# A change to a kernel

A Trainium2 kernel in Tile for eight cores. Each change is traced through the code before it is run; then its result is given, and at the end why.

## The inputs

From the reference program:

~~~python
kernel_name = 'mk_flamingo_gated_d2_seqx_r8_ec521e'
~~~

The reference program's inputs, by name, type and shape, before any split over the cores:

~~~text
x: bfloat16 [8, 128, 256]
fside_S2_0: bfloat16 [128]
ctx_2048: bfloat16 [8, 128, 256]
g_xattn: bfloat16 [2]
g_ffn: bfloat16 [2]
L0_xattn_k: bfloat16 [16, 256]
L0_ffn_router_w: bfloat16 [256, 8]
L0_ffn_gate_w: bfloat16 [8, 256, 256]
L0_ffn_up_w: bfloat16 [8, 256, 256]
L0_ffn_down_w: bfloat16 [8, 256, 256]
L0_ffn_shared_gate_w: bfloat16 [256, 256]
L0_ffn_shared_up_w: bfloat16 [256, 256]
L0_ffn_shared_down_w: bfloat16 [256, 256]
L1_xattn_ssm_kernel: bfloat16 [16, 256]
L1_xattn_D: bfloat16 [16]
L1_ffn_gate_w: bfloat16 [64, 256]
L1_ffn_gu_w: bfloat16 [64, 128, 256]
L1_ffn_dp_w: bfloat16 [64, 256, 64]
L1_ffn_sh_gate_w: bfloat16 [64, 256]
L1_ffn_sh_up_w: bfloat16 [64, 256]
L1_ffn_sh_down_w: bfloat16 [256, 64]
L1_ffn_sh_gate1_w: bfloat16 [1, 256]
~~~

## The kernel

This version passes the check below.

~~~python
from contextlib import ExitStack
import concourse.bass as bass
from concourse import mybir
f32 = mybir.dt.float32
bf = mybir.dt.bfloat16
i32 = mybir.dt.int32
A = mybir.AluOpType
AF = mybir.ActivationFunctionType
X_AX = mybir.AxisListType.X
CORES = ("core_a", "core_b", "hbm")
def input_shard_spec():
    return {
        "x": (None, CORES, None),
        "ctx_2048": (None, CORES, None),
        "fside_S2_0": (CORES,),
        "L0_xattn_k": (CORES, None),
        "L1_xattn_ssm_kernel": (CORES, None),
        "L1_xattn_D": (CORES,),
        "L1_ffn_gu_w": (CORES, None, None),
        "L1_ffn_dp_w": (CORES, None, None),
    }
def ap(t, off, dims):
    return bass.AP(tensor=t.tensor, offset=t.offset + off, ap=[list(t.ap[0])] + dims)
def kernel(tc, ins, outs):
    nc = tc.nc
    V, S, PE, G, SP = nc.vector, nc.scalar, nc.tensor, nc.gpsimd, nc.sync
    out = outs[0]
    ALL = [list(range(8))]
    with tc.sbuf_pool(name="sb", bufs=1) as p, \
         tc.sbuf_pool(name="wk", bufs=3) as wk, \
         tc.psum_pool(name="ptp", bufs=2) as ptp, \
         tc.psum_pool(name="pmm", bufs=5) as pmm, \
         tc.psum_pool(name="pac", bufs=1) as pac, \
         tc.tile_pool(name="dr", bufs=1, space=bass.MemoryType.DRAM) as dr, \
         tc.manual_schedule():
        def sb(shape, dt, name):
            return p.tile(shape, dt, name=name)
        def tpb(name):
            return ptp.tile([128, 1024], bf, name=name, tag="tp")
        def mm(name):
            return pmm.tile([128, 512], f32, name=name, tag="mm")
        xb = sb([128, 256], bf, "xb")
        cb = sb([128, 256], bf, "cb")
        kp = dr.tile([4, 384], bf, name="kp")
        zz = sb([4, 128], bf, "zz")
        wz = sb([128, 256], bf, "wz")
        dum = sb([128, 1], f32, "dum")
        gun = sb([128, 8, 256], bf, "gun")
        Ib = sb([128, 128], bf, "Ib")
        I32 = sb([128, 128], f32, "I32")
        gg = sb([128, 4], bf, "gg")
        skb = sb([16, 1], bf, "skb")
        Db = sb([128, 2], bf, "Db")
        R16 = sb([16, 8, 16], bf, "R16")
        Blk = sb([128, 16, 8], f32, "Blk")
        J = sb([128, 128], bf, "J")
        tg = sb([128, 4], f32, "tg")
        TT = sb([128, 4, 256], bf, "TT")
        V.memset(zz[:], 0.0)
        V.memset(wz[:], 0.0)
        V.memset(Ib[:], 0.0)
        V.memset(I32[:], 0.0)
        V.memset(dum[:], 0.0)
        V.memset(R16[:], 0.0)
        V.memset(Blk[:], 1.0)
        mh = sb([128, 1], f32, "mh")
        V.memset(mh[:], -0.5)
        E1 = sb([128, 8, 128], bf, "E1")
        V.memset(E1[:], 0.0)
        st0, st2 = sb([128, 9], f32, "st0"), sb([128, 9], f32, "st2")
        st1, st3 = sb([128, 15], f32, "st1"), sb([128, 15], f32, "st3")
        for st, n in ((st0, 6), (st1, 12), (st2, 6), (st3, 12)):
            V.memset(st[:, n:n + 2], 0.0)
            V.memset(st[:, n + 2:n + 3], 256e-5)
        SP.dma_start(out=xb[:], in_=ins["x"][:].rearrange("b d l -> (b d) l"))
        S.dma_start(out=kp[0:2, 128:384], in_=ins["L0_xattn_k"][:])
        G.dma_start(out=kp[:, 0:128], in_=zz[:])
        SP.dma_start(out=cb[:], in_=ins["ctx_2048"][:].rearrange("b d l -> (b d) l"))
        S.dma_start(out=kp[2:4, 128:384], in_=ins["L1_xattn_ssm_kernel"][:])
        SP.dma_start(out=gun[:, 0:4], in_=ins["L1_ffn_gu_w"][0:4].rearrange("e r h -> r e h"))
        S.activation(dum[:], dum[:], AF.Silu)
        kpa = kp[:]
        def load_tt(t):
            SP.dma_start(out=TT[:, 2 * t:2 * t + 2], in_=bass.AP(tensor=kpa.tensor, offset=kpa.offset + 1 + 768 * t,
                                                                 ap=[[1, 128], [384, 2], [1, 256]]))
        load_tt(0)
        for idt in (Ib, I32):
            G.affine_select(out=idt[:], in_=idt[:], pattern=[[-1, 128]], compare_op=A.not_equal, fill=1.0,
                            base=0, channel_multiplier=1)
        G.dma_start(out=skb[:], in_=ins["fside_S2_0"][:].rearrange("(d o) -> d o", o=1))
        G.affine_select(out=R16[:], in_=R16[:], pattern=[[0, 8], [1, 16]], compare_op=A.not_equal, fill=1.0,
                        base=0, channel_multiplier=-1)
        G.affine_select(out=Blk[:], in_=Blk[:], pattern=[[-8, 16], [0, 8]], compare_op=A.is_ge, fill=0.0,
                        base=0, channel_multiplier=1)
        G.affine_select(out=Blk[:], in_=Blk[:], pattern=[[8, 16], [0, 8]], compare_op=A.is_ge, fill=0.0,
                        base=7, channel_multiplier=-1)
        SP.dma_start(out=gun[:, 4:8], in_=ins["L1_ffn_gu_w"][4:8].rearrange("e r h -> r e h"))
        load_tt(1)
        SP.dma_start(out=gg[:, 0:2], in_=ins["g_xattn"][:].partition_broadcast(128))
        dpn = sb([128, 2, 8, 64], bf, "dpn")
        for ht in range(2):
            SP.dma_start(out=dpn[:, ht], in_=ins["L1_ffn_dp_w"][:, ht * 128:(ht + 1) * 128, :].rearrange("e h i -> h e i"))
        SP.dma_start(out=gg[:, 2:4], in_=ins["g_ffn"][:].partition_broadcast(128))
        SP.dma_start(out=Db[:], in_=ins["L1_xattn_D"][:].partition_broadcast(128))
        rw0 = sb([128, 2, 8], bf, "rw0")
        SP.dma_start(out=rw0[:], in_=ins["L0_ffn_router_w"][:].rearrange("(k p) e -> p k e", p=128))
        W0 = sb([128, 2, 9, 2, 256], bf, "W0")
        DW = sb([128, 2, 9, 256], bf, "DW")
        for gi, nm in enumerate(("L0_ffn_shared_gate_w", "L0_ffn_shared_up_w")):
            SP.dma_start(out=W0[:, :, 8, gi, :], in_=ins[nm][:].rearrange("(k p) f -> p k f", p=128))
        for eh in range(2):
            es = slice(eh * 4, eh * 4 + 4)
            for kt in range(2):
                for gi, nm in enumerate(("L0_ffn_gate_w", "L0_ffn_up_w")):
                    SP.dma_start(out=W0[:, kt, es, gi, :], in_=ins[nm][es, kt * 128:(kt + 1) * 128, :].rearrange("e p f -> p e f"))
        SP.dma_start(out=DW[:, :, 8, :], in_=ins["L0_ffn_shared_down_w"][:].rearrange("(k p) f -> p k f", p=128))
        for eh in range(2):
            es = slice(eh * 4, eh * 4 + 4)
            for kt in range(2):
                SP.dma_start(out=DW[:, kt, es, :], in_=ins["L0_ffn_down_w"][es, kt * 128:(kt + 1) * 128, :].rearrange("e p f -> p e f"))
        sgn = sb([128, 256], bf, "sgn")
        gwn = sb([65, 256], bf, "gwn")
        sdn = sb([128, 2, 128], bf, "sdn")
        V.memset(sdn[:, :, 0:64], 0.0)
        SP.dma_start(out=sgn[0:64], in_=ins["L1_ffn_sh_gate_w"][:])
        SP.dma_start(out=sgn[64:128], in_=ins["L1_ffn_sh_up_w"][:])
        SP.dma_start(out=gwn[0:64], in_=ins["L1_ffn_gate_w"][:])
        SP.dma_start(out=gwn[64:65], in_=ins["L1_ffn_sh_gate1_w"][:])
        SP.dma_start(out=sdn[:, :, 64:128], in_=ins["L1_ffn_sh_down_w"][:].rearrange("(k p) i -> p k i", p=128))
        def warm(n, rhs, out_ap):
            for _ in range(n):
                PE.matmul(out_ap, lhsT=wz[:, 0:128], rhs=rhs, start=True, stop=True)
        def rstd_pow(mv, tag):
            y = sb([128, 1], f32, "rs" + tag)
            G.tensor_tensor(y[:], mv[:, 1:2], mh[:], A.pow)
            return y
        def run(*fs):
            for f in fs:
                f()
        skp = pac.tile([128, 512], f32, name="skp", tag="ac")
        wm = mm("wm0")
        warm(13, wz[:], wm[:, 0:256])
        mv0 = sb([128, 2], f32, "mv0")
        V.bn_stats(st0[:, 0:6], xb[:])
        V.bn_aggr(mv0[:], st0[:])
        xba, cba = xb[:], cb[:]
        vr = sb([128, 256], f32, "vr")
        cr = sb([128, 256], bf, "cr")
        cs = sb([128, 256], f32, "cs")
        rs0 = rstd_pow(mv0, "0")
        for m in range(2):
            h = slice(m * 128, (m + 1) * 128)
            V.tensor_copy(cr[:, h], ap(cba, 127 + 128 * m, [[-1, 128]]))
            V.tensor_scalar(vr[:, h], ap(xba, 127 + 128 * m, [[-1, 128]]), mv0[:, 0:1], None, A.subtract)
        G.tensor_tensor(cs[:], cb[:], rs0[:, 0:1].to_broadcast([128, 256]), A.mult)
        vT = [mm("vT0"), mm("vT1")]
        ctp = tpb("ctp")
        cT = sb([128, 2, 128], bf, "cT")
        PE.transpose(ctp[:, 0:128], cr[:, 0:128], Ib[:])
        S.copy(cT[:, 0], ctp[:, 0:128])
        PE.transpose(vT[0][:, 0:128], vr[:, 0:128], I32[:])
        PE.transpose(ctp[:, 128:256], cr[:, 128:256], Ib[:])
        S.copy(cT[:, 1], ctp[:, 128:256])
        PE.transpose(vT[1][:, 0:128], vr[:, 128:256], I32[:])
        PE.matmul(skp[:, 256:257], lhsT=R16[:].rearrange("d b e -> d (b e)"), rhs=skb[:], start=True, stop=True)
        csp = mm("csp")
        for m in range(2):
            PE.transpose(csp[:, m * 128:(m + 1) * 128], cs[:, m * 128:(m + 1) * 128], I32[:])
        tps_a = tpb("wta")
        def wta(es):
            for e in es:
                for kt in range(2):
                    o = (e * 2 + kt) * 128
                    PE.transpose(tps_a[:, o:o + 128], gun[:, e, kt * 128:(kt + 1) * 128], Ib[:])
        wta((0, 1))
        vc = sb([128, 256], f32, "vc")
        G.tensor_tensor(vc[:], vr[:], cr[:], A.mult)
        T0 = sb([128, 2, 256], f32, "T0")
        cN = sb([128, 2, 128], f32, "cN")
        sk = sb([128, 1], f32, "sk")
        SM = sb([128, 128], f32, "SM")
        S.activation(sk[:], skp[:, 256:257], AF.Copy, scale=rs0[:, 0:1])
        for hh in range(2):
            S.copy(T0[:, hh, 0:128], TT[:, hh, 0:128])
        xg = sb([128, 256], f32, "xg")
        xr = sb([128, 256], f32, "xr")
        cTa, cNa = cT[:], cN[:]
        def colb(t, off, order):
            return ap(t, off, [[1, 8], [0, 8], [16, 8]] if order == "i" else [[0, 8], [1, 8], [16, 8]])
        ijb = lambda t: t.rearrange("p (i j b) -> p i j b", i=8, j=8)
        P, PH, PL = {}, {}, {}
        for m, hh in ((0, 0), (0, 1), (1, 0), (1, 1)):
            P[m, hh] = sb([128, 512], f32, f"P{m}{hh}")
            V.tensor_tensor(ijb(P[m, hh][:]), colb(vT[m][:], hh * 8, "i"), colb(cTa, m * 128 + hh * 8, "j"), A.mult)
        def split(k):
            PH[k] = sb([128, 512], bf, f"PH{k[0]}{k[1]}")
            PL[k] = sb([128, 512], bf, f"PL{k[0]}{k[1]}")
            S.copy(PH[k][:], P[k][:])
            G.tensor_tensor(PL[k][:], P[k][:], PH[k][:], A.subtract)
        attT = sb([128, 2, 128], f32, "attT")
        aTa = attT[:]
        Y, Z = {}, {}
        for hh in range(2):
            Y[0, hh] = mm(f"Y0{hh}")
        PE.matmul(Y[0, 0][:], lhsT=T0[:, 0, 0:128], rhs=P[0, 0][:], start=True, stop=True)
        PE.matmul(Y[0, 1][:], lhsT=T0[:, 1, 0:128], rhs=P[0, 1][:], start=True, stop=True)
        split((0, 1))
        S.copy(cN[:].rearrange("p a b -> p (a b)"), csp[:, 0:256])
        S.copy(T0[:, 0, 128:256], TT[:, 0, 128:256])
        split((1, 0))
        split((1, 1))
        S.activation(SM[:], Blk[:].rearrange("p a b -> p (a b)"), AF.Copy, scale=sk[:, 0:1])
        S.activation(tg[:, 0:2], gg[:, 0:2], AF.Tanh)
        for hh in range(2):
            Y[1, hh] = mm(f"Y1{hh}")
        PE.matmul(Y[1, 0][:], lhsT=T0[:, 0, 128:256], rhs=P[0, 0][:], start=True, stop=False)
        PE.matmul(Y[1, 0][:], lhsT=TT[:, 0, 0:128], rhs=PH[1, 0][:], start=False, stop=False)
        PE.matmul(skp[:, 0:256], lhsT=SM[:], rhs=vc[:], start=True, stop=True)
        PE.matmul(Y[1, 0][:], lhsT=TT[:, 0, 0:128], rhs=PL[1, 0][:], start=False, stop=True)
        PE.matmul(Y[1, 1][:], lhsT=TT[:, 1, 128:256], rhs=PH[0, 1][:], start=True, stop=False)
        PE.matmul(Y[1, 1][:], lhsT=TT[:, 1, 128:256], rhs=PL[0, 1][:], start=False, stop=False)
        PE.matmul(Y[1, 1][:], lhsT=TT[:, 1, 0:128], rhs=PH[1, 1][:], start=False, stop=False)
        PE.matmul(Y[1, 1][:], lhsT=TT[:, 1, 0:128], rhs=PL[1, 1][:], start=False, stop=True)
        def zmul(lt, hh):
            Z[lt, hh] = wk.tile([128, 512], f32, name=f"Z{lt}{hh}", tag="Z")
            V.tensor_tensor(ijb(Z[lt, hh][:]), ijb(Y[lt, hh][:]), colb(cNa, lt * 128 + hh * 8, "i"), A.mult)
        def zred(lt, hh):
            V.tensor_reduce(ap(aTa, lt * 128 + hh * 8, [[1, 8], [16, 8]]),
                            Z[lt, hh][:].rearrange("p (i j b) -> p j b i", i=8, j=8), X_AX, A.add)
        It0 = sb([128, 128], f32, "It0")
        S.activation(It0[:], I32[:], AF.Copy, scale=tg[:, 0:1])
        S.activation(xg[:].rearrange("p (m q) -> p m q", m=2), ap(skp[:], 127, [[128, 2], [-1, 128]]), AF.Copy, scale=tg[:, 0:1])
        G.tensor_tensor(xr[:], xg[:], cb[:], A.mult)
        T1 = sb([128, 2, 256], bf, "T1")
        S.activation(T1[:], TT[:, 2:4, :], AF.Copy, scale=tg[:, 1:2])
        S.activation(tg[:, 2:4], gg[:, 2:4], AF.Tanh)
        Pm, Pb, Pi = sb([128, 128], f32, "Pm"), sb([128, 128], bf, "Pb"), sb([128, 128], f32, "Pi")
        nat, per = "p (b h i) -> p h b i", "p (h b i) -> p h b i"
        for dst, src, d, o in ((Pm, I32, per, nat), (Pb, Ib, per, nat), (Pi, I32, nat, per)):
            S.copy(dst[:].rearrange(d, h=2, b=8), src[:].rearrange(o, h=2, b=8))
        att = [mm("att0")]
        def att_mm(lt, start, stop):
            PE.matmul(att[lt][:, 0:128], lhsT=attT[:, lt, :], rhs=It0[:], start=start, stop=stop)
        def xs_mm(lt, start, stop):
            l = slice(lt * 128, (lt + 1) * 128)
            PE.matmul(att[lt][:, 0:128], lhsT=Ib[:], rhs=xb[:, l], start=start, stop=False)
            PE.matmul(att[lt][:, 0:128], lhsT=I32[:], rhs=xr[:, l], start=False, stop=stop)
        NI = 6
        Z1 = sb([128, 8, 128], f32, "Z1x")
        def zmul1(hh, i0, n):
            V.tensor_tensor(ap(Z1[:], i0 * 128 + hh * 8, [[128, n], [1, 8], [16, 8]]), ijb(Y[1, hh][:])[:, i0:i0 + n],
                            ap(cNa, 128 + hh * 8 + i0, [[1, n], [0, 8], [16, 8]]), A.mult)
        def zred1(hh):
            V.tensor_reduce(ap(aTa, 128 + hh * 8, [[1, 8], [16, 8]]), ap(Z1[:], hh * 8, [[1, 8], [16, 8], [128, NI]]), X_AX, A.add)
        zmul(0, 0)
        zmul(0, 1)
        zred(0, 0)
        zred(0, 1)
        zmul1(0, 0, 8)
        zred1(0)
        zmul1(1, NI, 8 - NI)
        zmul1(1, 0, NI)
        zred1(1)
        att.append(mm("att1"))
        att_mm(0, True, False)
        xs_mm(0, False, True)
        xs_mm(1, True, False)
        for i in range(NI, 8):
            PE.matmul(att[1][:, 0:128], lhsT=Z1[:, i, :], rhs=It0[:], start=False, stop=False)
        att_mm(1, False, True)
        wta((2, 3))
        WG = [sb([128, 8, 768 if k < 3 else 256], bf, f"WG{k}") for k in range(4)]
        WU3 = sb([128, 8, 256], bf, "WU3")
        WD3 = sb([128, 8, 256], bf, "WD3")
        pd3 = sb([128, 256], bf, "pd3")
        cst = ExitStack()
        cc = cst.enter_context(tc.collective(replica_groups=ALL, shared_outs=[w[:] for w in WG + [WU3, WD3]], sems=6))
        pc = [sb([128, 768 if k < 3 else 512], bf, f"pc{k}") for k in range(4)]
        def pc_gu(tps, k, eng=S.copy):
            for e2 in range(2):
                pca = pc[k][:]
                o = (2 * (k % 2) + e2) * 256
                eng(ap(pca, e2 * 64, [[128, 2], [256, 2], [1, 64]]),
                       tps[:, o:o + 256].rearrange("p (kt g i) -> p kt g i", kt=2, g=2))
        pc_gu(tps_a, 0)
        tps_d = pmm.tile([128, 1024], bf, name="wtd", tag="mm")
        def trig(k):
            cc.remote_dma_broadcast_einops(WG[k][:], pc[k][:] if k < 3 else pc[k][:, 0:256], remote_sem=cc.sems[k], repeat="R p f -> S p R f")
        def wtd(ks):
            for k in ks:
                for ht in range(2):
                    o = (k * 2 + ht) * 128
                    PE.transpose(tps_d[:, o:o + 128], dpn[:, ht, 2 * k:2 * k + 2, :].rearrange("h e i -> h (e i)"), Ib[:])
        wtd((0, 1, 2, 3))
        def pc_d(k):
            S.copy(pc[k][:, 512:768] if k < 3 else pd3[:], tps_d[:, k * 256:(k + 1) * 256])
        for lt in range(2):
            V.bn_stats(st1[:, lt * 6:lt * 6 + 6], att[lt][:, 0:128])
        tps_b = pmm.tile([128, 1024], bf, name="wtb", tag="mm")
        def wtb(e):
            for kt in range(2):
                o = (e * 2 + kt) * 128
                PE.transpose(tps_b[:, o:o + 128], gun[:, 4 + e, kt * 128:(kt + 1) * 128], Ib[:])
        wtb(0)
        wtb(1)
        Q = {}
        def qmul(m, hh):
            Q[m, hh] = sb([128, 512], bf, f"Q{m}{hh}")
            o = m * 128 + hh * 8
            G.tensor_tensor(Q[m, hh][:].rearrange("p (j b i) -> p j b i", j=8, b=8), ap(cTa, o, [[0, 8], [16, 8], [1, 8]]),
                            ap(cTa, o, [[1, 8], [16, 8], [0, 8]]), A.mult)
        qmul(0, 0)
        acc = pac.tile([128, 512], f32, name="acc0", tag="ac")
        mv1 = sb([128, 2], f32, "mv1")
        xh = sb([128, 2, 256], bf, "xh")
        xT = sb([128, 4, 128], bf, "xT")
        def xp_mm(xt, o, hl, kt):
            PE.matmul(xt[:, o:o + 128], lhsT=xh[:, hl, kt * 128:(kt + 1) * 128], rhs=Pb[:], start=True, stop=True)
        def xpose0(kt):
            xt = ptp.tile([128, 512], f32, name="xt00", tag="tp") if kt == 0 else mm("xt01")
            xp_mm(xt, 0, 0, kt)
            S.copy(xT[:, kt, :], xt[:, 0:128])
        def xpose1():
            xt = ptp.tile([128, 512], f32, name="xt1", tag="tp")
            for kt in range(2):
                xp_mm(xt, kt * 128, 1, kt)
            S.copy(xT[:, 2:4, :].rearrange("p a b -> p (a b)"), xt[:, 0:256])
        V.bn_aggr(mv1[:], st1[:])
        for kt in range(2):
            V.tensor_scalar(xh[:, 0, kt * 128:(kt + 1) * 128], att[kt][:, 0:128], mv1[:, 0:1], None, A.subtract)
        rm1, rmp = sb([128, 1], f32, "rm1"), sb([128, 1], f32, "rmp")
        rs1 = rmp[:, 0:1]
        G.tensor_tensor(rm1[:, 0:1], mv1[:, 1:2], mh[:], A.pow)
        ms2 = sb([128, 8], f32, "ms2")
        lg = acc[:, 256:264]
        mx = sb([128, 8], f32, "mx")
        th = sb([128, 8], f32, "th")
        sc = sb([128, 8], f32, "sc")
        ms = sb([128, 8], f32, "ms")
        Hs, B0, HT0 = {}, {}, {}
        def up_mm(e, kts=(0, 1)):
            if 0 in kts:
                B0[e] = mm(f"gu{e}")
            for kt in kts:
                PE.matmul(B0[e][:], lhsT=xT[:, kt, :], rhs=W0[:, kt, e].rearrange("p g f -> p (g f)"),
                          start=(kt == 0), stop=(kt == 1))
        SS0 = {}
        def up_s(e):
            SS0[e] = wk.tile([128, 256], bf, name=f"S0{e}", tag="S0")
            S.activation(SS0[e][:], B0[e][:, 0:256], AF.Silu, scale=rs1 if e == 8 else ms[:, e:e + 1])
        def up_h(e):
            Hs[e] = p.tile([128, 256], bf, name=f"H0{e}")
            V.scalar_tensor_tensor(Hs[e][:], B0[e][:, 256:512], rt1[:, 0:1] if e == 8 else ms2[:, e:e + 1], SS0[e][:], A.mult, A.mult)
        def up_act(e):
            up_s(e)
            up_h(e)
        def up(e):
            up_mm(e)
            up_act(e)
        def dn_t(grp, eng):
            t = tpb(f"ht{grp[0]}")
            for n, e in enumerate(grp):
                for f in range(2):
                    PE.transpose(t[:, (n * 2 + f) * 128:(n * 2 + f + 1) * 128], Hs[e][:, f * 128:(f + 1) * 128], Ib[:])
            HT = wk.tile([128, 4, 128], bf, name=f"HT{grp[0]}", tag="HT")
            w = len(grp) * 256
            eng(HT[:].rearrange("p a b -> p (a b)")[:, 0:w], t[:, 0:w])
            HT0[grp] = HT
        n_dn = [0]
        def dn_m(grp, only=None):
            for n, e in enumerate(grp):
                if only not in (None, e):
                    continue
                for f in range(2):
                    PE.matmul(acc[:, 0:256], lhsT=HT0[grp][:, n * 2 + f, :], rhs=DW[:, f, e, :],
                              start=False, stop=(n_dn[0] == 17))
                    n_dn[0] += 1
        VC, SC = V.tensor_copy, S.copy
        xpose0(0)
        wtb(2)
        xpose0(1)
        wtb(3)
        for kt in range(2):
            V.scalar_tensor_tensor(xh[:, 1, kt * 128:(kt + 1) * 128], att[kt][:, 0:128], mv1[:, 0:1],
                                   xh[:, 0, kt * 128:(kt + 1) * 128], A.subtract, A.subtract)
        up_mm(8, (0,))
        PE.matmul(acc[:, 264:265], lhsT=Pm[:], rhs=rm1[:], start=True, stop=True)
        V.tensor_copy(rmp[:], acc[:, 264:265])
        hr1 = sb([128, 1], f32, "hr1")
        V.tensor_scalar(hr1[:], rs1, 0.5, None, A.mult)
        rt1 = sb([128, 1], f32, "rt1")
        V.tensor_tensor(rt1[:], rs1, tg[:, 2:3], A.mult)
        pc_gu(tps_b, 2, V.tensor_copy)
        pc_gu(tps_b, 3, V.tensor_copy)
        xpose1()
        up_mm(8, (1,))
        up_mm(0, (0,))
        for n, q in enumerate((0, 1, 2, 3)):
            PE.matmul(lg[:, 0:8], lhsT=xT[:, q, :], rhs=rw0[:, q % 2, :], start=(n == 0), stop=(n == 3))
        up_mm(0, (1,))
        up_s(8)
        S.activation(th[:], lg[:, 0:8], AF.Tanh, scale=hr1[:, 0:1])
        V.max(mx[:], lg[:, 0:8])
        V.tensor_scalar(sc[:], th[:], 1.0, hr1[:, 0:1], A.add, A.mult)
        V.scalar_tensor_tensor(ms[:], lg[:, 0:8], mx[:, 0:1], sc[:], A.is_ge, A.mult)
        up_h(8)
        pc_gu(tps_a, 1)
        V.tensor_scalar(ms2[:], ms[:], tg[:, 2:3], None, A.mult)
        up_act(0)
        pc_d(0)
        up(1)
        pc_d(1)
        up_mm(2)
        for hl in range(2):
            PE.matmul(acc[:, 0:256], lhsT=Pb[:], rhs=xh[:, hl, :], start=(hl == 0), stop=False)
        up_mm(3)
        dn_t((8, 0), VC)
        up_act(2)
        up_act(3)
        pc_d(2)
        pc_d(3)
        up(4)
        up(5)
        dn_m((8, 0))
        dn_t((1, 2), SC)
        up_mm(6)
        up_s(6)
        dn_t((3, 4), VC)
        up_h(6)
        up(7)
        dn_m((1, 2))
        dn_t((5,), SC)
        dn_m((3, 4), 3)
        dn_t((6,), SC)
        dn_m((3, 4), 4)
        dn_t((7,), VC)
        dn_m((5,))
        dn_m((6,))
        dn_m((7,))
        Df = sb([128, 2], f32, "Df")
        for m, hh in ((0, 1), (1, 0), (1, 1)):
            qmul(m, hh)
        trig(0)
        trig(1)
        G.memset(J[:], 0.0)
        G.affine_select(out=J[:], in_=J[:], pattern=[[1, 128]], compare_op=A.not_equal, fill=1.0,
                        base=-127, channel_multiplier=1)
        G.tensor_tensor(Df[:], Db[:], tg[:, 1:2].to_broadcast([128, 2]), A.mult)
        for hh in range(2):
            jt = sb([128, 128], bf, f"jt{hh}")
            G.tensor_tensor(jt[:], J[:], Df[:, hh:hh + 1].to_broadcast([128, 128]), A.mult)
            G.tensor_tensor(T1[:, hh, 0:128], jt[:], T1[:, hh, 0:128], A.add)
        trig(2)
        trig(3)
        for k in range(4):
            cc.wait_inc(cc.sems[k], 16, acquire=[WG[k][:]])
        Yp = []
        yb = sb([128, 4, 256], bf, "yb")
        for jp in range(4):
            y = mm(f"Y1{jp}")
            for j in (2 * jp, 2 * jp + 1):
                o, c = (j % 2) * 256, slice(j * 64, (j + 1) * 64)
                for hh in range(2):
                    PE.matmul(y[64 * hh:64 * hh + 64, o:o + 256], lhsT=Q[0, hh][:, c], rhs=T1[:, hh, :],
                              start=True, stop=False, tile_position=(0, 64 * hh))
                for hh in range(2):
                    PE.matmul(y[64 * hh:64 * hh + 64, o + 128:o + 256], lhsT=Q[1, hh][:, c], rhs=T1[:, hh, 0:128],
                              start=False, stop=True, tile_position=(0, 64 * hh))
            Yp.append(y)
        def evac(jp):
            S.copy(yb[:, 2 * jp:2 * jp + 2, :].rearrange("p j l -> p (j l)"), Yp[jp][:])
        def zmul2(jp, src):
            V.tensor_tensor(z1[:, 2 * jp:2 * jp + 2, :], src, ap(x2a, 0, [[0, 2], [1, 256]]), A.mult)
        mv2 = sb([128, 2], f32, "mv2")
        V.bn_stats(st2[:, 0:6], acc[:, 0:256])
        V.bn_aggr(mv2[:], st2[:])
        rs2 = rstd_pow(mv2, "2")
        x2b = sb([128, 256], bf, "x2b")
        V.tensor_scalar(x2b[:], acc[:, 0:256], mv2[:, 0:1], None, A.subtract)
        x2 = sb([128, 256], f32, "x2")
        z1 = sb([128, 8, 256], bf, "z1")
        x2a = x2b[:]
        evac(0)
        S.copy(x2[:], acc[:, 0:256])
        S.activation(ap(E1[:], 0, [[129, 8], [8, 2], [16, 8]]), ap(Blk[:], 0, [[0, 8], [64, 2], [8, 8]]), AF.Copy, scale=rs2[:, 0:1])
        for j in (3, 2):
            S.copy(yb[:, j, :], Yp[1][:, (j % 2) * 256:(j % 2) * 256 + 256])
        def zmul1j(eng, j):
            eng.tensor_tensor(z1[:, j, :], yb[:, j, :], x2b[:], A.mult)
        zmul1j(G, 1)
        zmul1j(G, 3)
        zmul1j(V, 0)
        for jp in (2, 3):
            zmul2(jp, Yp[jp][:].rearrange("p (j l) -> p j l", j=2))
        zmul1j(V, 2)
        a1 = [mm("a1"), mm("a1b")]
        def a1_mm(js, h, stop):
            l = slice(h * 128, (h + 1) * 128)
            for j in js:
                PE.matmul(a1[h][:, 0:128], lhsT=E1[:, j, :], rhs=z1[:, j, l], start=False, stop=(stop and j == js[-1]))
        for h in range(2):
            PE.matmul(a1[h][:, 0:128], lhsT=Pi[:], rhs=x2[:, h * 128:(h + 1) * 128], start=True, stop=False)
        for js in ((0, 1), (4, 5), (6, 7), (3, 2)):
            for h in range(2):
                a1_mm(js, h, js[0] == 3)
        tps = pmm.tile([128, 1024], bf, name="shw", tag="mm")
        for kt in range(2):
            PE.transpose(tps[:, kt * 128:(kt + 1) * 128], sgn[:, kt * 128:(kt + 1) * 128], Ib[:])
            PE.transpose(tps[:, 256 + kt * 66:256 + kt * 66 + 65], gwn[:, kt * 128:(kt + 1) * 128], Ib[0:65, 0:65])
            PE.transpose(tps[:, 512 + kt * 128:512 + (kt + 1) * 128], sdn[:, kt, :], Ib[:])
        sgT = sb([128, 2, 128], bf, "sgT")
        gwT = sb([128, 2, 66], bf, "gwT")
        sdT = sb([128, 256], bf, "sdT")
        S.copy(sgT[:].rearrange("p a b -> p (a b)"), tps[:, 0:256])
        for kt in range(2):
            o = 256 + kt * 66
            S.mul(gwT[:, kt, 0:64].rearrange("p (e k r) -> p e k r", e=2, k=4),
                  tps[:, o:o + 64].rearrange("p (r k e) -> p e k r", e=2, k=4), 0.5)
            S.mul(gwT[:, kt, 64:65], tps[:, o + 64:o + 65], 0.5)
        S.copy(sdT[:], tps[:, 512:768])
        wm = mm("wm3")
        mv3 = sb([128, 2], f32, "mv3")
        for h in range(2):
            V.bn_stats(st3[:, h * 6:h * 6 + 6], a1[h][:, 0:128])
        V.bn_aggr(mv3[:], st3[:])
        rs3 = rstd_pow(mv3, "3")
        x3c = sb([128, 256], f32, "x3c")
        for h in (0, 1):
            V.tensor_scalar(x3c[:, h * 128:(h + 1) * 128], a1[h][:, 0:128], mv3[:, 0:1], None, A.subtract)
        acc1 = [pac.tile([128, 512], f32, name="acc1", tag="ac")]
        m13 = sb([128, 1], f32, "m13")
        x3 = sb([128, 256], f32, "x3")
        G.tensor_tensor(m13[:], mv1[:, 0:1], mv3[:, 0:1], A.add)
        G.tensor_tensor(x3[:], x3c[:], m13[:, 0:1].to_broadcast([128, 256]), A.add)
        xc = [sb([128, 128], bf, f"xc{kt}") for kt in range(2)]
        V.tensor_scalar(xc[0][:], x3c[:, 0:128], rs3[:, 0:1], None, A.mult)
        S.mul(xc[1][:], x3c[:, 128:256], rs3[:, 0:1])
        uT = [sb([128, 128], bf, f"uT{kt}") for kt in range(2)]
        for kt in range(2):
            xct = tpb(f"xct{kt}")
            PE.transpose(xct[:, 0:128], xc[kt][:], Ib[:])
            (VC, SC)[kt](uT[kt][:], xct[:, 0:128])
        lgA, lgB = mm("lgA"), mm("lgB")
        for kt in range(2):
            PE.matmul(lgA[:, 0:65], lhsT=uT[kt][:], rhs=gwT[:, kt, 0:65], start=(kt == 0), stop=(kt == 1))
        H0, HW, Bg, Bu = {}, {}, {}, {}
        def up1_mm(c, parts=(0, 1)):
            k, r4 = c // 2, (c % 2) * 4
            if 0 in parts:
                Bg[c], Bu[c] = mm(f"Bg{c}"), mm(f"Bu{c}")
            for gi in parts:
                B = (Bg[c], Bu[c])[gi]
                for r in range(4):
                    for kt in range(2):
                        o = (gi * 256 if k < 3 else 0) + kt * 128
                        PE.matmul(B[:, r * 128:(r + 1) * 128], lhsT=(WU3 if k == 3 and gi else WG[k])[:, r4 + r, o:o + 128],
                                  rhs=uT[kt][:], start=(kt == 0), stop=(kt == 1))
        S1 = {}
        def up1_s(c):
            S1[c] = wk.tile([128, 512], bf, name=f"S1{c}", tag="S1")
            S.activation(S1[c][:], Bg[c][:], AF.Silu)
        def up1_h(c):
            H0[c] = p.tile([128, 512], bf, name=f"H1{c}")
            V.tensor_tensor(H0[c][:], Bu[c][:], S1[c][:], A.mult)
        wd = dr.tile([64, 128], bf, name="wd")
        WB = [sb([128, 8, 128], bf, f"WB{h}") for h in range(4)]
        def hw(c):
            o = (c % 2) * 4
            HW[c] = p.tile([128, 512], bf, name=f"HW{c}")
            V.tensor_tensor(HW[c][:], H0[c][:], WB[c // 2][:, o:o + 4, :].rearrange("p a t -> p (a t)"), A.mult)
        def dn1(c, h):
            k, r4 = c // 2, (c % 2) * 4
            for r in range(4):
                PE.matmul(acc1[h][:, 0:128], lhsT=HW[c][:, r * 128:(r + 1) * 128],
                          rhs=(WG[k][:, r4 + r, 512 + h * 128:640 + h * 128] if k < 3
                               else WD3[:, r4 + r, h * 128:(h + 1) * 128]),
                          start=(c == 0 and r == 0), stop=(c == 7 and r == 3))
        m8 = sb([128, 8], f32, "m8")
        te = sb([128, 64], f32, "te")
        tsg = sb([128, 1], f32, "tsg")
        den = sb([128, 64], f32, "den")
        msk = sb([128, 64], f32, "msk")
        sm = sb([128, 1], f32, "sm")
        WH = sb([128, 128], bf, "WH")
        WHT = sb([128, 128], bf, "WHT")
        sg = sb([128, 1], f32, "sg")
        SSh = sb([128, 64], bf, "SSh")
        V.max(m8[:], lgA[:, 0:64])
        S.activation(te[:], lgA[:, 0:64], AF.Tanh, scale=-1.0, bias=m8[:, 0:1])
        up1_mm(0)
        for kt in range(2):
            PE.matmul(lgB[:, 0:128], lhsT=uT[kt][:], rhs=sgT[:, kt, :], start=(kt == 0), stop=(kt == 1))
        V.tensor_scalar(den[:], te[:], 0.5, 0.5, A.mult, A.add)
        V.tensor_scalar(msk[:], lgA[:, 0:64], m8[:, 7:8], None, A.is_ge)
        S.activation(tsg[:], lgA[:, 64:65], AF.Tanh)
        V.reciprocal(den[:], den[:])
        up1_s(0)
        S.activation(SSh[:], lgB[:, 0:64], AF.Silu)
        V.tensor_scalar(sg[:], tsg[:], 0.5, 0.5, A.mult, A.add)
        V.scalar_tensor_tensor(WH[:, 0:64], den[:], 1.0, msk[:], A.subtract, A.mult, accum_out=sm[:])
        tw = tpb("tw")
        V.scalar_tensor_tensor(WH[:, 64:128], lgB[:, 64:128], sg[:, 0:1], SSh[:], A.mult, A.mult)
        up1_mm(1)
        PE.transpose(tw[:, 0:128], WH[:], Ib[:])
        V.tensor_copy(WHT[:], tw[:, 0:128])
        SP.dma_start(out=wd[:], in_=WHT[0:64])
        wda = wd[:]
        up1_h(0)
        up1_s(1)
        V.reciprocal(sm[:], sm[:])
        ts = sb([128, 1], f32, "ts")
        V.tensor_tensor(ts[:], sm[:], tg[:, 3:4], A.mult)
        hold = sb([128, 1], f32, "hold")
        G.tensor_copy(hold[:], ts[:])
        cc.remote_dma_broadcast_einops(WU3[:], pc[3][:, 256:512], remote_sem=cc.sems[4], repeat="R p f -> S p R f")
        cc.wait_inc(cc.sems[4], 16, acquire=[WU3[:]])
        for h in range(4):
            for e2 in range(2):
                (SP, G)[e2].dma_start(out=WB[h][e2 * 64:(e2 + 1) * 64].rearrange("p a t -> p (a t)"),
                             in_=bass.AP(tensor=wda.tensor, offset=wda.offset + (e2 * 32 + h * 8) * 128,
                                         ap=[[0, 64], [1, 1024]]))
        G.tensor_copy(dum[0:1], WB[1][0:1, 0, 0:1])
        cc.remote_dma_broadcast_einops(WD3[:], pd3[:], remote_sem=cc.sems[5], repeat="R p f -> S p R f")
        cc.wait_inc(cc.sems[5], 16, acquire=[WD3[:]])
        cst.close()
        up1_h(1)
        shp = ptp.tile([128, 512], f32, name="shp", tag="tp")
        x3s = sb([128, 256], f32, "x3s")
        for c in range(2, 8):
            up1_mm(c)
            up1_s(c)
            if c == 6:
                hw(0)
                hw(1)
            up1_h(c)
            if c == 6:
                hw(2)
                hw(3)
            if c == 2:
                PE.matmul(shp[:, 0:256], lhsT=WHT[:], rhs=sdT[:], start=True, stop=True)
                V.scalar_tensor_tensor(x3s[:], shp[:, 0:256], tg[:, 3:4], x3[:], A.mult, A.add)
        for c in range(4, 8):
            hw(c)
        acc1.append(mm("acc1b"))
        for c in range(6):
            for h in range(2):
                dn1(c, h)
        for h in range(2):
            dn1(6, h)
            dn1(7, h)
        x4 = sb([128, 256], bf, "x4")
        for h in range(2):
            l = slice(h * 128, (h + 1) * 128)
            V.scalar_tensor_tensor(x4[:, l], acc1[h][:, 0:128], ts[:, 0:1], x3s[:, l], A.mult, A.add)
        PC = ((0, 2), (2, 2), (4, 2), (6, 2))
        ev = [sb([128, n, 256], bf, f"ev{b}") for b, n in PC]
        with tc.collective(replica_groups=ALL, shared_outs=[e[:] for e in ev], sems=len(PC)) as cc:
            for h, (b, n) in enumerate(PC):
                cc.remote_dma_broadcast_einops(ev[h][:], x4[b * 16:(b + n) * 16, :], remote_sem=cc.sems[h],
                                               repeat="R (b d) l -> S (R d) b l", sizes={"b": n})
            for h in range(len(PC)):
                cc.wait_inc(cc.sems[h], 16, acquire=[ev[h][:]])
        for h, (b, n) in enumerate(PC):
            (SP, S)[h % 2].dma_start(out=out[b:b + n].rearrange("b r l -> r b l"), in_=ev[h][:])
~~~

## The check

Each version is built for the chip and then run in the instruction-level simulator with its race detector on. The run must end, and the outputs must be finite and agree with the reference within bounds. A version can fail by a data race, a semaphore race, a deadlock, NaN or inf, wrong values, a read of memory that it has not written, or a refusal by the build. The simulator fills memory that was never written with NaN and refuses most reads of bytes that still belong to an earlier tile. Tile gives a tile its slot at its first write; tiles of one tag take their slots in the order in which the code first writes them, while other ready work may be reordered; a deadlock over slots is found when the kernel is built.

## Change 1, to the kernel above

~~~diff
--- before.py
+++ after.py
@@ -519,6 +519,7 @@
             S.mul(gwT[:, kt, 64:65], tps[:, o + 64:o + 65], 0.5)
         S.copy(sdT[:], tps[:, 512:768])
         wm = mm("wm3")
+        warm(3, wz[:], wm[:, 0:253])
         mv3 = sb([128, 2], f32, "mv3")
         for h in range(2):
             V.bn_stats(st3[:, h * 6:h * 6 + 6], a1[h][:, 0:128])
~~~

### Trace

1. The diff has one hunk and adds one line: `warm(3, wz[:], wm[:, 0:253])`, placed after `wm = mm("wm3")` and before `mv3`. It touches SBUF tile `wz`, a new first write of PSUM tile `wm3` (pool `pmm`, tag "mm", 5 slots), and the TensorE queue. No semaphore and no DMA changes.

2. Expansion of the helper. `def warm(n, rhs, out_ap)` runs `PE.matmul(out_ap, lhsT=wz[:, 0:128], rhs=rhs, start=True, stop=True)` n times. Trips 0, 1 and 2 are identical: lhsT is `wz[:, 0:128]`, [128, 128] bf16; rhs is `wz[:]`, [128, 256] bf16 from `wz = sb([128, 256], bf, "wz")`; out is `wm[:, 0:253]`, [128, 253] f32.

3. Are the operands written? `V.memset(wz[:], 0.0)` writes all 256 columns at the start, and nothing later writes `wz`. The read has a writer under that name, so NaN and unwritten reads are out.

4. Does the output fit its bank? `mm` gives [128, 512] f32, 2 KiB, one bank; 253 columns are 1012 bytes starting at offset 0. Bank size and fp32 output are legal. TensorE writing PSUM from SBUF operands is legal too.

5. Do the operand sizes agree with one another? A matmul computes `lhsT.T @ rhs`: [128, 128] transposed times [128, 256] gives [128, 256]. The output names 253 columns. The Trainium skill's tensor engine page says one rhs column streams in per cycle and results emerge one column each, so N of the moving operand is N of the output. 256 against 253 leaves three result columns with no destination.

6. Is this pattern found elsewhere with equal counts? The earlier call is `warm(13, wz[:], wm[:, 0:256])`: 256 moving, 256 out. Other matmuls match also: `skp[:, 256:257]` with `skb` of 1 column, `lgA[:, 0:65]` with `gwT[:, kt, 0:65]`, `acc[:, 264:265]` with `rm1` of 1 column, `y[..., o:o + 256]` with `T1[:, hh, :]` of 256. No printed matmul has a moving count that differs from the output count, so there is no sign that a shorter output is trimmed silently. The count stands as a real disagreement in the new line.

7. Can some other reading rescue it? 253 is prime to 256 apart from 1; no rearrangement or broadcast maps one on the other, and no perf mode is passed. The moving operand is not sliced: `rhs` is the whole `wz[:]`. The mismatch is there in each of the three trips, with fixed shapes known while the kernel is traced.

8. Slots, for the rest. Does an additional live "mm" tile block? Tiles first written nearby are `a1`, `a1b`, `shw`, now `wm3`, then `lgA`, `lgB`, `Bg0`, `Bu0`. `wm3` has only the three matmuls as accessors, so its release depends on TensorE alone. `a1` and `a1b` are released after `bn_stats` and the `x3c` subtracts, `shw` after the copies to `sgT`, `gwT`, `sdT`; all of those precede the tiles that need their slots. No cycle appears.

9. Races. `wm3` may reuse a bank of a `Yp` tile, last read by `evac`-type copies or `zmul2`, whose results feed `z1` and so the `a1` matmuls already queued before. Tile places the waits on slot release, and nobody reads `wm3`. Nothing unordered is found here.

10. Values. `wm3` is read by no later line, and zeros would be written in any case, so no output value could change were the instruction accepted.

11. Weighing. Slots, races and values all close; the single open fault is the shape disagreement of step 5, which is static and met as soon as the matmul is constructed, before any simulation. The forecast is that the build refuses the kernel over a 256-column moving operand and a 253-column output. What remains for a pass is a builder that does not compare the two counts, which the printed lines do not suggest.

Verdict before the run: the build refuses it (chance of passing: 5 in 100).

### Result

The version was refused by the build.

~~~text
AssertionError: matmul output free dimension mismatch: expected 256 (rhs free dimension), but got 253
~~~

## Trying a fix

Step 5 of the trace found this fault. The message's 256 is the free size of the rhs `wz[:]`, and its 253 is the width of the output `wm[:, 0:253]` in the added `warm` line. A repair has to make both counts equal; slicing the rhs to `wz[:, 0:253]` does so and keeps the chosen output width.

~~~diff
--- before.py
+++ after.py
@@ -520,5 +520,5 @@
         S.copy(sdT[:], tps[:, 512:768])
         wm = mm("wm3")
-        warm(3, wz[:], wm[:, 0:253])
+        warm(3, wz[:, 0:253], wm[:, 0:253])
         mv3 = sb([128, 2], f32, "mv3")
         for h in range(2):
~~~

With the slice, each of the three matmuls streams 253 columns into 253 columns, 1012 bytes inside one bank, and `wz` is fully written by its memset. The new risk is the odd width, which fp32 output permits, and the extra live `mm` tile `wm3`, which the mismatch kept from being tested. Its slot comes free after the three matmuls and the tiles before it have readers placed earlier, so a pass is likely. Chance of passing: 92 in 100.

The patched version passed the check.

The run confirms that equal widths of 253 pass the build and the simulator, with the odd width and the extra `wm3` tile included; the patched version was not run on a chip. The patch cures the fault. It keeps the three matmuls and the output slice of the change, and adds no order. The only other `warm` call passes matching widths, so no other place needs mending. One reason given before the run was too broad: `a1` and `a1b` are first written before `wm3`, but their readers, the `bn_stats` calls and the `x3c` subtractions, stand after the `warm` line. `wm3` does not need the slot of either, since the other three of the five `mm` slots belong to tiles whose readers stand before that line.

## Why change 1 failed

The deciding rule is that, when no perf mode is passed, a matmul's output has one column for each column of its moving operand, here the whole of whatever is passed as `rhs`. The builder's message states it, and the Trainium skill's tensor engine page supports it with `lhsT.T @ rhs`. Before the change `wm = mm("wm3")` stood with no matmul into it, so no widths met there.

On a chip. The build refuses this version, so no program exists and nothing reaches a chip.

The trace in hindsight. The forecast was right, and step 5 decided it. Step 6 added that the other printed matmuls have matching counts, which holds on recount.

Step 8 gives a wrong order: `up1_mm(0)` writes `Bg0` and `Bu0` before the first matmul into `lgB`, so the tiles are first written as `lgA`, `Bg0`, `Bu0`, `lgB`. The forecast does not rest on that order.

The result settles the doubt left in step 11, whether the builder compares the two counts: it does. Slots, races and values in steps 8 to 10 could not be run in the refused version. The patched version ran with the same tile and the same number of matmuls, and no second fault showed.

To carry over. When a change adds a matmul or a warm-up call that takes its output slice as an argument, compare the column count of the rhs actually passed with that of the output slice; when no perf mode is passed, the builder requires them to be equal even when nobody reads the result.
